# A change to a kernel

A Trainium2 kernel in raw Bass. Each change is traced through the code before it is run; then its result is given, and at the end why.

## The inputs

From the reference program:

~~~python
kernel_name = 'mk_macaron_d1_jaxref_r8_c8e35f'
_drawn_inputs = setup_inputs
def setup_inputs(seed: int=0):
    np.random.seed(seed)
    _w = jnp.asarray
    def _L0_attn_setup():
        import jax, jax.numpy as jnp
        import numpy as np
        DIM = 128
        def _circ_conv(x, key):
            D = x.shape[-1]
            return jnp.fft.irfft(jnp.fft.rfft(x, axis=-1) * jnp.fft.rfft(key), n=D, axis=-1)
        def _circ_corr(x, key):
            D = x.shape[-1]
            return jnp.fft.irfft(jnp.fft.rfft(x, axis=-1) * jnp.conj(jnp.fft.rfft(key)), n=D, axis=-1)
        key = jax.random.key(seed)
        k0, k1, k2 = jax.random.split(key, 3)
        B, T, D = (4, 256, DIM)
        x = jax.random.normal(k0, (B, T, D), dtype=jnp.float32)
        bind_key = jax.random.normal(k1, (D,), dtype=jnp.float32) * 0.02
        unbind_key = jax.random.normal(k2, (D,), dtype=jnp.float32) * 0.02
        gate = jnp.ones((1,), dtype=jnp.float32)
        decay = jnp.asarray(0.9, dtype=jnp.float32)
        return {'x': x, 'bind_key': bind_key, 'unbind_key': unbind_key, 'gate': gate, 'decay': decay}
    _L0_attn_in = _L0_attn_setup()
    def _L0_ffn_setup():
        import jax, jax.numpy as jnp
        import numpy as np
        B, T, C, H, E = (1, 32, 128, 256, 8)
        STD = 0.02
        key = jax.random.key(seed)
        ks = jax.random.split(key, 8)
        f32 = jnp.float32
        return {'x': jax.random.normal(ks[0], (B, T, C), f32), 'up': jax.random.normal(ks[1], (E, H, C), f32) * STD, 'gate': jax.random.normal(ks[2], (E, H, C), f32) * STD, 'down': jax.random.normal(ks[3], (E, C, H), f32) * STD, 'router': jax.random.normal(ks[4], (E, C), f32) * STD, 'w_up_s': jax.random.normal(ks[5], (H, C), f32) * STD, 'w_gate_s': jax.random.normal(ks[6], (H, C), f32) * STD, 'w_down_s': jax.random.normal(ks[7], (C, H), f32) * STD}
    _L0_ffn_in = _L0_ffn_setup()
    _d = {'L0_attn_x': _L0_attn_in['x'], 'L0_attn_bind_key': _L0_attn_in['bind_key'], 'L0_attn_unbind_key': _L0_attn_in['unbind_key'], 'L0_attn_gate': _L0_attn_in['gate'], 'L0_attn_decay': _L0_attn_in['decay'], 'L0_ffn_up': _L0_ffn_in['up'], 'L0_ffn_gate': _L0_ffn_in['gate'], 'L0_ffn_down': _L0_ffn_in['down'], 'L0_ffn_router': _L0_ffn_in['router'], 'L0_ffn_w_up_s': _L0_ffn_in['w_up_s'], 'L0_ffn_w_gate_s': _L0_ffn_in['w_gate_s'], 'L0_ffn_w_down_s': _L0_ffn_in['w_down_s']}
    _x0 = _d['L0_attn_x']
    _d['L0_attn_x'] = jax.random.normal(jax.random.fold_in(jax.random.key(seed), 1), (16, 256, 128), dtype=_x0.dtype)
    del _x0
    return _d
def setup_inputs(seed=0):
    import zlib
    import numpy as np
    out = dict(_drawn_inputs(seed))
    spreads = {}
    factors = {'L0_ffn_up': 8.0,
     'L0_ffn_gate': 8.0,
     'L0_ffn_down': 8.0,
     'L0_ffn_router': 8.0,
     'L0_ffn_w_up_s': 8.0,
     'L0_ffn_w_gate_s': 8.0,
     'L0_ffn_w_down_s': 8.0}
    for name, (base, spread) in spreads.items():
        noise = np.random.default_rng([zlib.crc32(name.encode()), seed]).standard_normal(out[name].shape)
        drawn = base * np.exp(spread * noise) if base else spread * noise
        out[name] = jnp.asarray(drawn.astype(out[name].dtype))
    for name, factor in factors.items():
        out[name] = (out[name] * factor).astype(out[name].dtype)
    return out
~~~

## The kernel

This version passes the check below. Parts that the changes do not touch are left out, as marked.

~~~python
from contextlib import ExitStack
import concourse.bass as bass
from concourse import mybir
ALU = mybir.AluOpType
ACT = mybir.ActivationFunctionType
AX = mybir.AxisListType
F32 = mybir.dt.float32
BF16 = mybir.dt.bfloat16
I32 = mybir.dt.int32
P = 128
C = 128
E = 8
SHARED = E
H = 256
HH = H // P
B, T = 16, 256
N = B * T
NT = N // P
TPG = 4
G = NT // TPG
GC = TPG * P
ROW = C + 4
CAP = N + P
X_LOADS = ((0, 1), (1, 2), (2, 4), (4, G))
NB = NT + E - 1
NBL = NB + 1
PADS_SP = 5
WR = 4
FETCH = 3
BU = 8
PAIRS = BU // 2
DUMP = N + E * P
EPS = 1e-05
LOADS = NBL // BU
ROUTE_STEPS = 7
RSTD_STEPS = 4
TAB_STEPS = 15
N_CONST = 10
N_TABLE_CONST = 6 + BU
def slot_blocks(s):
    return len(range(s, NB, BU))
def ahead(j, s):
    return not isinstance(j, int) or j * BU + s + 3 < NBL
def with_blocks(eng, step):
    for s in range(BU):
        step(0, s)
    with eng.Fori(1, NB // BU) as j:
        for s in range(BU):
            step(j, s)
    for b in range(NB // BU * BU, NB):
        step(b // BU, b % BU, more=b + 1 < NB)
def build(nc, x_in, gu_in, dn_in, router_in, bind_in, unbind_in, gate_in, decay_in, out):
    x_dram = x_in.rearrange("b t c -> (b t) c").rearrange("(i p) c -> p i c", p=P)
    out_dram = out.rearrange("b t c -> (b t) c").rearrange("(i p) c -> p i c", p=P)
    dispatched = nc.dram_tensor("dispatched", [E * CAP, ROW], F32, kind="Internal")
    returned = nc.dram_tensor("returned", [DUMP * (E + 1), C], F32, kind="Internal")
    returned_tiles = returned[0:N, :].rearrange("(i p) c -> p i c", p=P)
    with ExitStack() as ctx:
        def sb(name, shape, dt=F32):
            return ctx.enter_context(nc.sbuf_tensor(name, shape, dt))
        def sem(name):
            return ctx.enter_context(nc.semaphore(name))
        gu = sb("gu", [P, E + 1, 2 * H])
        dn = sb("dn", [P, E + 1, HH, C])
        routerT = sb("routerT", [P, E])
        ident = sb("ident", [P, P])
        before = sb("before", [P, P], BF16)
# ... lines 68 to 80 left out
        mix = sb("mix", [P, C])
        gate = sb("gate", [P, 1])
        decay = sb("decay", [P, 2])
        keep = sb("keep", [P, GC])
        xres = sb("xres", [P, NT, C])
        xn = sb("xn", [P, NT, ROW])
        xa = sb("xa", [P, 2 * TPG, C])
        back = sb("back", [P, NT, C])
        xnT = sb("xnT", [P, 2, GC])
        scanned = sb("scanned", [P, 2, GC])
        st = {k: sb("st_" + k, [P, TPG, 6]) for k in "fa"}
        mv = {k: sb("mv_" + k, [P, NT, 2]) for k in "fa"}
        var = {k: sb("var_" + k, [P, TPG]) for k in "fa"}
        mr = {k: sb("mr_" + k, [P, TPG]) for k in "fa"}
        scale = {k: sb("scale_" + k, [P, NT]) for k in "fa"}
# ... lines 96 to 131 left out
        bank = [ctx.enter_context(nc.psum_tensor(f"bank{i}", [P, GC], F32)) for i in range(8)]
        tp = {"f": bank[0], "a": bank[1]}
        rt = bank[2]
        o_ps = bank[3]
        g_ps, u_ps = [bank[4], bank[6]], [bank[5], bank[7]]
        LOG, RANK, TOT = slice(0, 32), slice(32, 64), slice(64, 64 + E)
# ... lines 138 to 149 left out
        xnT_ready = sem("xnT_ready")
# ... lines 151 to 155 left out
        gu_done = sem("gu_done")
        silu_done, mult_done = sem("silu_done"), sem("mult_done")
        down_done, half_done = sem("down_done"), sem("half_done")
# ... lines 159 to 161 left out
        x1_done, scan_done, mixed = sem("x1_done"), sem("scan_done"), sem("mixed")
        selfed, x2_done = sem("selfed"), sem("x2_done")
# ... lines 164 to 168 left out
        blk_gu, blk_silu, blk_mul = sem("blk_gu"), sem("blk_silu"), sem("blk_mul")
        blk_dn, blk_y = sem("blk_dn"), sem("blk_y")
        x3_done, stored = sem("x3_done"), sem("stored")
        block = ctx.enter_context(nc.Block())
        def tiles(buf, k):
            return buf[:, k * TPG:(k + 1) * TPG, :]
        def cols(buf, k):
            return buf[:, k * TPG:(k + 1) * TPG]
        def tile(buf, i):
            return buf[:, bass.ds(i, 1), :].rearrange("p a c -> p (a c)")
        def by_tile(ap):
            return ap.rearrange("p (t e) -> p t e", t=TPG)
        def valid(k):
            return 0 <= k < G
        def is_int(j):
            return isinstance(j, int)
        def steps(body, lag, ahead):
            for k in range(-ahead, G + lag):
                body(k)
        def expert_of(digits, b):
            return digits >> 3 * ((b - FETCH) % BU) & E - 1
        def load_digits(eng, i):
            return eng.value_load(tab_exp[0:1, bass.ds(i, 1)], min_val=0, max_val=E ** BU - 1)
        def send_pads(eng, experts):
            for e in experts:
                row = eng.value_load(pad_row[0:1, e:e + 1], min_val=0, max_val=E * CAP - P)
                eng.dma_start(dispatched[bass.ds(row, P), :], pads[:, e, :]).then_inc(pad_sent, 16)
        def stand(eng):
            eng.nop(nofuse=True)
        def wait_pos(eng, s, value):
            if not (isinstance(value, int) and value <= 0):
                eng.wait_ge(s, value)
        @block.sync
        def _(sp):
            def load_x(i):
                lo, hi = X_LOADS[i]
                sp.dma_start(xres[:, lo * TPG:hi * TPG, :], x_dram[:, lo * TPG:hi * TPG, :]).then_inc(x_in[i], 16)
            load_x(0)
            load_x(1)
            sp.dma_start(routerT[:], router_in).then_inc(small_in, 16)
            sp.dma_start(gu[:, SHARED, :], gu_in[:, SHARED, :]).then_inc(shared_in, 16)
            sp.dma_start(dn[:, SHARED, :, :], dn_in[:, SHARED, :, :]).then_inc(shared_in, 16)
            load_x(2)
            for key, hank in ((bind_in, hank_b), (unbind_in, hank_u)):
# ... lines 213 to 216 left out
            load_x(3)
            sp.dma_start(gu[:, 0:E, :], gu_in[:, 0:E, :]).then_inc(experts_in, 16)
            sp.dma_start(dn[:, 0:E, :, :], dn_in[:, 0:E, :, :]).then_inc(experts_in, 16)
            def block_row(b):
                return sp.value_load(tab_row[0:1, bass.ds(b, 1)], min_val=0, max_val=E * CAP - P)
            def load_block(f, j, s, row=None):
                b = j * BU + s
                wait_pos(sp, blk_turn, f * (NBL // 2) + (j - 1) * PAIRS + s // 2 + 1)
                stand(sp)
                first_use = isinstance(j, int) and j == 0
                wait_pos(sp, blk_tok, f * NB if first_use else f * NB + b - BU + 1)
                stand(sp)
                if row is None:
                    row = block_row(b)
                sp.dma_start(xs[:, s, :], dispatched[bass.ds(row, P), :]).then_inc(blk_in[s], 16)
            sp.wait_ge(table_const, N_TABLE_CONST)
            for f in range(2):
# ... lines 234 to 246 left out
                for k in range(G):
                    sp.dma_start(tiles(back, k), returned_tiles[:, k * TPG:(k + 1) * TPG, :]).then_inc(back_in[k], 16)
            sp.wait_ge(stored, 16 * G)
        @block.gpsimd
        def _(pool):
            chained = [0]
            small = dict(allow_small_or_imprecise_dtypes=True)
            def chain(ins):
                chained[0] += 1
                ins.then_inc(const_chain, 1)
                pool.wait_ge(const_chain, chained[0])
# ... lines 258 to 280 left out
            def scatter(f, k):
                pool.wait_ge(slotted, f * G + k + 1)
                for i in range(k * TPG, (k + 1) * TPG):
                    nc.gpsimd.indirect_dma_start(
                        dispatched[:, :], bass.IndirectOffsetOnAxis(slot[:, i:i + 1], 0),
                        xn[:, i, :], None, bounds_check=last_row).then_inc(sent, 16)
            def first_ffn(k):
                if valid(k + 2):
                    rstd("f", k + 2, k + 2)
                if valid(k):
                    scatter(0, k)
            def middle(k):
                if valid(k + 4):
                    rstd("a", k + 4, k + 4)
                if valid(k + 2):
                    rstd("f", G + k + 2, k + 2)
                if valid(k):
                    scatter(1, k)
            def experts(f):
                def tokens(j, s):
                    pool.wait_ge(blk_in[s], (f * LOADS + j + 1) * 16)
                    wait_pos(pool, blk_out[s], (f * slot_blocks(s) + j) * 16)
                    nc.gpsimd.tensor_tensor(token[:, s:s + 1], xs[:, s, C:C + 1].bitcast(I32),
                                            to_replica[:, bass.ds(j * BU + s, 1)], ALU.add).then_inc(blk_tok, 1)
                def send(j, s):
                    pool.wait_ge(blk_tok, f * NB + j * BU + s + 1)
                    pool.wait_ge(blk_y, f * NB + j * BU + s + 1)
                    stand(pool)
                    nc.gpsimd.indirect_dma_start(
                        returned[:, :], bass.IndirectOffsetOnAxis(token[:, s:s + 1], 0),
                        ey[:, s, :], None, bounds_check=last_back).then_inc(blk_out[s], 16)
                def step(j, s, more=True):
                    if more:
                        tokens(j + (s + 1) // BU, (s + 1) % BU)
                    send(j, s)
                pool.wait_ge(table_ready, f + 1)
                tokens(0, 0)
                with_blocks(pool, step)
# ... lines 319 to 339 left out
            chain(nc.gpsimd.memset(pads[:], 0.0))
            nc.gpsimd.iota(pads[:, :, C:C + 1].bitcast(I32), [[P, E], [0, 1]], base=N, channel_multiplier=1,
                           **small).then_inc(table_const, 1)
            for k in range(1, G):
                first_ffn(k)
            experts(0)
            steps(middle, 0, 4)
            experts(1)
        @block.scalar
        def _(act):
            def norm(kind, n, k, dst, at):
                act.wait_ge(rstd_done[kind], (n + 1) * RSTD_STEPS)
                for t in range(TPG):
                    i = k * TPG + t
                    last = nc.scalar.activation(dst[:, at * TPG + t, 0:C], xres[:, i, :], ACT.Identity,
                                                bias=shift[kind][:, i:i + 1], scale=scale[kind][:, i:i + 1])
                last.then_inc(normed[kind], 1)
            def add_self(k):
                act.wait_ge(normed["a"], k + 1)
                for i in range(k * TPG, (k + 1) * TPG):
                    last = nc.scalar.activation(xres[:, i, :], xres[:, i, :], ACT.Identity,
                                                bias=shift["a"][:, i:i + 1], scale=scale_more[:, i:i + 1])
                last.then_inc(selfed, 1)
            def evac_rows(n):
                act.wait_ge(turned["f"], n + 1)
                wait_pos(act, gu_done, (n - 1) * HH)
                nc.scalar.activation(xnT[:, n % 2, :], tp["f"][:], ACT.Copy).then_inc(xnT_ready, 1)
            def silu_half(n, h):
                act.wait_ge(gu_done, n * HH + h + 1)
                wait_pos(act, mult_done, (n - 1) * HH + h + 1)
                nc.scalar.activation(sg[:, h, :], g_ps[h][:], ACT.Silu).then_inc(silu_done, 1)
            def front(f, k):
                n = f * G + k
                if valid(k):
                    evac_rows(n)
                if f == 1 and valid(k + 2):
                    add_self(k + 2)
                if valid(k + 1):
                    norm("f", n + 1, k + 1, xn, k + 1)
                if valid(k - 1):
                    silu_half(n - 1, 0)
                if f == 1 and valid(k + 3):
                    wait_pos(act, turned["a"], k + 2)
                    norm("a", k + 3, k + 3, xa, (k + 3) % 2)
                if valid(k - 1):
                    silu_half(n - 1, 1)
                if k == G - 1:
                    act.wait_ge(pads_at, f + 1)
                    send_pads(act, range(PADS_SP, E))
            def experts(f):
                def evac_pair(j, pair):
                    act.wait_ge(blk_turn, f * LOADS * PAIRS + j * PAIRS + pair + 1)
                    n = j * BU + pair * 2 - 2
                    wait_pos(act, blk_gu, f * NB if isinstance(n, int) and n < 2 else f * NB + n)
                    nc.scalar.activation(xsT[:, pair % 2, :, :],
                                         bank[pair % 2][:, 0:2 * P].rearrange("p (s c) -> p s c", s=2),
                                         ACT.Copy).then_inc(blk_xT, 1)
                def silu(b, r):
                    act.wait_ge(blk_gu, f * NB + b + 1)
                    wait_pos(act, blk_mul, f * NB + b - WR + 1)
                    nc.scalar.activation(eg[:, r, :], bank[4 + r][:, 0:H], ACT.Silu).then_inc(blk_silu, 1)
                def copy_up(b, r, e):
                    wait_pos(act, blk_gu, f * NB + b - WR + 1)
                    stand(act)
                    nc.scalar.activation(wgu[:, r, :], tile(gu, e), ACT.Copy).then_inc(blk_wgu, 1)
                def step(j, s, more=True):
                    b = j * BU + s
                    if s == 0:
                        digits[0] = load_digits(act, j + 1)
                    if more:
                        silu(b + 1, (s + 1) % WR)
                    if is_int(j) and b == 0:
                        evac_pair(0, 1)
                    if not is_int(j) or b + FETCH < NB:
                        copy_up(b + FETCH, (s + FETCH) % WR, expert_of(digits[0], s + FETCH))
                    if s % 2 and ahead(j, s):
                        evac_pair(j + (s + 3) // BU, (s + 3) % BU // 2)
                wait_pos(act, blk_gu, f * NB)
                act.wait_ge(experts_in, 16 * 2)
                act.wait_ge(table_ready, f + 1)
                digits = [load_digits(act, 0)]
                for b in range(FETCH):
                    copy_up(b, b, expert_of(digits[0], b))
                evac_pair(0, 0)
                silu(0, 0)
                with_blocks(act, step)
            def first_ffn(k):
                front(0, k)
                if k == 0:
                    act.wait_ge(small_in, 16 * 5)
                    nc.scalar.activation(decay[:, 1:2], decay[:, 0:1], ACT.Tanh, scale=0.5).then_inc(tanh_done, 1)
            steps(first_ffn, 1, 1)
            experts(0)
            steps(lambda k: front(1, k), 1, 3)
            experts(1)
            for k in range(G):
                act.wait_ge(x3_done, k + 1)
                act.dma_start(out_dram[:, k * TPG:(k + 1) * TPG, :], tiles(xres, k)).then_inc(stored, 16)
        @block.vector
        def _(dve):
            def stats_of(kind, n, k):
                wait_pos(dve, stats[kind], n)
                for t in range(TPG):
                    moments(kind, k, t)
                aggregate(kind, n, k)
            def moments(kind, k, t):
                nc.vector.bn_stats(st[kind][:, t, :], xres[:, k * TPG + t, :]).then_inc(bn_done[kind], 1)
            def aggregate(kind, n, k):
                dve.wait_ge(bn_done[kind], (n + 1) * TPG)
                for t in range(TPG):
                    last = nc.vector.bn_aggr(mv[kind][:, k * TPG + t, :], st[kind][:, t, :])
                last.then_inc(stats[kind], 1)
            def add_half(k, what, done):
                nc.vector.scalar_tensor_tensor(out=tiles(xres, k), in0=what, scalar=0.5, in1=tiles(xres, k),
                                               op0=ALU.mult, op1=ALU.add).then_inc(done, 1)
            def add_back(f, k, done):
                dve.wait_ge(back_in[k], 16 * (f + 1))
                add_half(k, tiles(back, k), done)
            def scan(k):
                dve.wait_ge(turned["a"], k + 1)
                wait_pos(dve, mixed, k - 1)
                nc.vector.tensor_tensor_scan(scanned[:, k % 2, :], keep[:], tp["a"][:], 0.0, ALU.mult,
                                             ALU.add).then_inc(scan_done, 1)
            def add_retrieved(k):
                dve.wait_ge(mixed, k + 1)
                dve.wait_ge(selfed, k + 1)
                nc.vector.tensor_tensor(tiles(xres, k), by_tile(o_ps[:]), tiles(xres, k), ALU.add).then_inc(x2_done, 1)
                dve.wait_ge(x2_done, k + 1)
            def mult(n, h):
                dve.wait_ge(silu_done, n * HH + h + 1)
                wait_pos(dve, down_done, n - 1)
                nc.vector.tensor_tensor(hs[:, n % 2, h, :], sg[:, h, :], u_ps[h][:], ALU.mult).then_inc(mult_done, 1)
            def add_shared(n, k):
                dve.wait_ge(down_done, n + 1)
                add_half(k, by_tile(o_ps[:]), half_done)
            def choose(n, q, kind, m, k):
                step = [0]
                def link(ins):
                    step[0] += 1
                    ins.then_inc(route, 1)
                    if valid(k) and step[0] <= TPG:
                        moments(kind, k, step[0] - 1)
                    dve.wait_ge(route, n * ROUTE_STEPS + step[0])
                lg, pr, one = by_tile(rt[:, LOG]), by_tile(prefer[:]), chosen[:, q, 0:TPG, :]
                dve.wait_ge(logits, n + 1)
                wait_pos(dve, route, n * ROUTE_STEPS)
                if valid(k):
                    wait_pos(dve, stats[kind], m)
                link(nc.vector.tensor_reduce(top[:], lg, AX.X, ALU.max))
                link(nc.vector.tensor_tensor(cand[:], lg, top[:].unsqueeze(2).to_broadcast([P, TPG, E]), ALU.is_ge))
                link(nc.vector.tensor_tensor(cand[:], cand[:], pr, ALU.mult))
                link(nc.vector.tensor_reduce(first[:], cand[:], AX.X, ALU.max))
                link(nc.vector.tensor_tensor(one, pr, first[:].unsqueeze(2).to_broadcast([P, TPG, E]), ALU.is_equal))
                with nc.allow_low_precision("whole numbers up to NT"):
                    nc.vector.tensor_reduce(chosen[:, 1 - q, TPG, :], chosen[:, q, :, :].rearrange("p t e -> p e t"),
                                            AX.X, ALU.add).then_inc(route, 1)
                if valid(k):
                    aggregate(kind, m, k)
            def place_rows(n, k, q):
                dve.wait_ge(ranked, n + 1)
                wait_pos(dve, slotted, n)
                nc.vector.tensor_tensor(place[:], by_tile(rt[:, RANK]), chosen[:, q, 0:TPG, :],
                                        ALU.mult).then_inc(route, 1)
                if valid(k - 1):
                    mult(n - 1, 1)
                dve.wait_ge(route, (n + 1) * ROUTE_STEPS)
                with nc.allow_low_precision("whole numbers"):
                    nc.vector.tensor_reduce(cols(slot, k), place[:], AX.X, ALU.add).then_inc(slotted, 1)
            def front(f, k):
                n, q = f * G + k, k % 2
                kind, later = ("f", k + 2) if f == 0 else ("a", k + 4)
                if f == 0 and valid(later):
                    load = [i for i, (lo, hi) in enumerate(X_LOADS) if lo <= later < hi][0]
                    dve.wait_ge(x_in[load], 16)
                if valid(k):
                    choose(n, q, kind, later, later)
                elif valid(later):
                    stats_of(kind, later, later)
                if k == G:
                    tables()
                if valid(k - 1):
                    mult(n - 1, 0)
                if f == 1 and valid(k + 2):
                    add_retrieved(k + 2)
                    stats_of("f", n + 2, k + 2)
                if valid(k):
                    place_rows(n, k, q)
                elif valid(k - 1):
                    mult(n - 1, 1)
                if k == G - 1:
                    pads_behind(f)
                if k == G + 1:
                    first_weights(f)
                if valid(k - 2):
                    add_shared(n - 2, k - 2)
                if k == G - 1:
                    block_experts()
            def middle(k):
                if valid(k + 2):
                    scan(k + 2)
                if valid(k + 4):
                    add_back(0, k + 4, x1_done)
                    dve.wait_ge(x1_done, k + 5)
                front(1, k)
            def pads_behind(f):
                dve.wait_ge(totals, f + 1)
                if f == 0:
                    dve.wait_ge(table_const, N_TABLE_CONST)
                wait_pos(dve, table_ready, f)
                nc.vector.tensor_tensor(pad_row[:], rt[:, TOT], pad_base[:], ALU.add).then_inc(pads_at, 1)
            tab_steps = [0]
            def link(ins):
                tab_steps[0] += 1
                ins.then_inc(tabs, 1)
                dve.wait_ge(tabs, tab_steps[0])
            def block_experts():
                tot = rt[:, TOT]
                link(nc.vector.tensor_scalar(n_up[:], tot, float(P - 1), None, ALU.add))
                link(nc.vector.tensor_scalar(n_blk[:], n_up[:], P.bit_length() - 1, None, ALU.logical_shift_right))
                link(nc.vector.tensor_copy(blk[:], n_blk[:]))
                link(nc.vector.tensor_tensor(blk_upto[:], upto[:], blk[:].unsqueeze(1).to_broadcast([P, E, E]),
                                             ALU.mult))
                link(nc.vector.tensor_reduce(blk_end[:], blk_upto[:], AX.X, ALU.add))
                link(nc.vector.tensor_scalar(last_blk[:], blk_end[:, E - 1:E], -1.0, None, ALU.add))
                link(nc.vector.tensor_scalar(real_blk[:], block_no[:], last_blk[:], None, ALU.min))
                link(nc.vector.tensor_tensor(past[:], real_blk[:].unsqueeze(2).to_broadcast([P, NBL, E]),
                                             blk_end[:].unsqueeze(1).to_broadcast([P, NBL, E]), ALU.is_ge))
                link(nc.vector.tensor_reduce(blk_exp[:, BU - FETCH:BU - FETCH + NBL], past[:], AX.X, ALU.add))
                link(nc.vector.tensor_scalar(unused[:], blk[:], float(-P), float(CAP), ALU.mult, ALU.add))
            def tables():
                link(nc.vector.tensor_tensor(past_n[:], past[:], unused[:].unsqueeze(1).to_broadcast([P, NBL, E]),
                                             ALU.mult))
                link(nc.vector.tensor_reduce(blk_from[:], past_n[:], AX.X, ALU.add))
                link(nc.vector.scalar_tensor_tensor(out=to_replica[:], in0=real_blk[:], scalar=float(-DUMP),
                                                    in1=block_dump[:], op0=ALU.mult, op1=ALU.add))
                link(nc.vector.tensor_tensor(packed[:], blk_exp[:].rearrange("p (j s) -> p j s", s=BU),
                                             digit[:].unsqueeze(1).to_broadcast([P, LOADS + 1, BU]), ALU.mult))
                with nc.allow_low_precision("whole numbers below 2 ** 24"):
                    link(nc.vector.tensor_reduce(tab_exp[:], packed[:], AX.X, ALU.add))
                nc.vector.scalar_tensor_tensor(out=tab_row[:], in0=real_blk[:], scalar=float(P), in1=blk_from[:],
                                               op0=ALU.mult, op1=ALU.add).then_inc(table_ready, 1)
            def copy_down(f, b, r, e):
                wait_pos(dve, blk_dn, f * NB + b - WR + 1)
                stand(dve)
                nc.vector.tensor_copy(wdn[:, r, :], tile(dn[:].rearrange("p e h c -> p e (h c)"),
                                                         e)).then_inc(blk_wdn, 1)
            def first_weights(f):
                wait_pos(dve, blk_dn, f * NB)
                dve.wait_ge(experts_in, 16 * 2)
                dve.wait_ge(table_ready, f + 1)
                digits = load_digits(dve, 0)
                for b in range(FETCH):
                    copy_down(f, b, b, expert_of(digits, b))
            def experts(f):
                def mul(b, r):
                    dve.wait_ge(blk_silu, f * NB + b + 1)
                    wait_pos(dve, blk_dn, f * NB + b - WR + 1)
                    nc.vector.tensor_tensor(eh[:, r, :], eg[:, r, :], bank[4 + r][:, H:2 * H],
                                            ALU.mult).then_inc(blk_mul, 1)
                def evac_y(j, s):
                    dve.wait_ge(blk_dn, f * NB + j * BU + s + 1)
                    wait_pos(dve, blk_out[s], 16 * (f * slot_blocks(s) + j))
                    nc.vector.tensor_copy(ey[:, s, :], bank[2 + s % 2][:, 0:C]).then_inc(blk_y, 1)
                def step(j, s, more=True):
                    b = j * BU + s
                    if s == 0:
                        digits[0] = load_digits(dve, j + 1)
                    if more:
                        mul(b + 1, (s + 1) % WR)
                    if not is_int(j) or b > 1:
                        evac_y(j + (s - 2) // BU, (s - 2) % BU)
                    if not is_int(j) or b + FETCH < NB:
                        copy_down(f, b + FETCH, (s + FETCH) % WR, expert_of(digits[0], s + FETCH))
                digits = [None]
                mul(0, 0)
                with_blocks(dve, step)
                for b in range(NB - 2, NB):
                    evac_y(b // BU, b % BU)
            def prepare_attention():
                dve.wait_ge(mix_raw, 1)
                nc.vector.tensor_scalar(mix[:], tp["a"][:, 0:C], gate[:], None, ALU.mult).then_inc(setup, 1)
                dve.wait_ge(tanh_done, 1)
                nc.vector.tensor_scalar(decay[:, 0:1], decay[:, 1:2], 0.5, 0.5, ALU.mult, ALU.add).then_inc(setup, 1)
                nc.vector.memset(keep[:], 1.0).then_inc(setup, 1)
                dve.wait_ge(setup, 3)
                nc.vector.tensor_scalar(keep[:], keep[:], decay[:, 0:1], None, ALU.mult).then_inc(setup, 1)
                dve.wait_ge(setup, 4)
                nc.vector.memset(keep[:].rearrange("p (b t) -> p b t", t=T)[:, :, 0], 0.0).then_inc(setup, 1)
                dve.wait_ge(setup, 5)
            def first_ffn(k):
                front(0, k)
                if k == 0:
                    prepare_attention()
            steps(first_ffn, 2, 2)
            nc.vector.memset(chosen[:, 0, TPG, :], 0.0).then_inc(setup, 1)
            experts(0)
            steps(middle, 2, 4)
            experts(1)
            for k in range(G):
                add_back(1, k, x3_done)
        @block.tensor
        def _(pe):
            def turn(kind, n, src, at, free):
                pe.wait_ge(normed[kind], n + 1)
                wait_pos(pe, free, n)
                for t in range(TPG):
                    last = nc.tensor.transpose(tp[kind][:, t * P:(t + 1) * P], src[:, at * TPG + t, 0:C], ident[:])
                last.then_inc(turned[kind], 1)
            def gate_up(n, h):
                pe.wait_ge(xnT_ready, n + 1)
                wait_pos(pe, mult_done, (n - 1) * HH + h + 1)
                for ps, at in ((g_ps[h], h * P), (u_ps[h], H + h * P)):
                    last = nc.tensor.matmul(ps[:], gu[:, SHARED, at:at + P], xnT[:, n % 2, :], start=True, stop=True)
                last.then_inc(gu_done, 1)
            def down(n):
                pe.wait_ge(mult_done, (n + 1) * HH)
                for t in range(TPG):
                    for h in range(HH):
                        last = nc.tensor.matmul(o_ps[:, t * C:(t + 1) * C], hs[:, n % 2, h, t * P:(t + 1) * P],
                                                dn[:, SHARED, h, :], start=(h == 0), stop=(h == HH - 1))
                last.then_inc(down_done, 1)
            def front(f, k):
                n, q = f * G + k, k % 2
                if valid(k - 1):
                    gate_up(n - 1, 0)
                if valid(k):
                    pe.wait_ge(xnT_ready, n + 1)
                    wait_pos(pe, route, n * ROUTE_STEPS)
                    for t in range(TPG):
                        last = nc.tensor.matmul(rt[:, t * E:(t + 1) * E], xnT[:, q, t * P:(t + 1) * P], routerT[:],
                                                start=True, stop=True)
                    last.then_inc(logits, 1)
                if valid(k + 1):
                    turn("f", n + 1, xn, k + 1, xnT_ready)
                if f == 1 and valid(k + 2):
                    pe.wait_ge(scan_done, k + 3)
                    if valid(k - 3):
                        pe.wait_ge(half_done, n - 2)
                    for t in range(TPG):
                        last = nc.tensor.matmul(o_ps[:, t * C:(t + 1) * C], scanned[:, q, t * P:(t + 1) * P],
                                                mix[:], start=True, stop=True)
                    last.then_inc(mixed, 1)
                if valid(k - 1):
                    gate_up(n - 1, 1)
                if valid(k):
                    pe.wait_ge(route, n * ROUTE_STEPS + ROUTE_STEPS - 1)
                    if k == G - 1:
                        count_all()
                    ranks = by_tile(rt[:, RANK])
                    nc.tensor.matmul(ranks, before[:], chosen[:, q, 0:TPG, :], start=True, stop=False)
                    for t in range(TPG - 1):
                        nc.tensor.matmul(ranks[:, t + 1:TPG, :], ones[:],
                                         chosen[:, q, t:t + 1, :].to_broadcast([P, TPG - 1 - t, E]),
                                         start=False, stop=False)
                    nc.tensor.matmul(ranks, ones[:], chosen[:, q, TPG:TPG + 1, :].to_broadcast([P, TPG, E]),
                                     start=False, stop=False)
                    nc.tensor.matmul(ranks, ones[:], region[:].unsqueeze(1).to_broadcast([P, TPG, E]),
                                     start=False, stop=True).then_inc(ranked, 1)
                if valid(k - 2):
                    if f == 1 and valid(k + 2):
                        pe.wait_ge(x2_done, k + 3)
                    else:
                        wait_pos(pe, half_done, n - 2)
                    down(n - 2)
                if f == 1 and valid(k + 3):
                    turn("a", k + 3, xa, 1 - q, scan_done)
            def count_all():
                nc.tensor.matmul(rt[:, TOT], ones[:], chosen[:, G % 2, TPG, :], start=True,
                                 stop=True).then_inc(totals, 1)
            def experts(f):
                def turn_pair(j, pair):
                    n = f * LOADS * PAIRS + j * PAIRS + pair
                    wait_pos(pe, blk_xT, n - 1)
                    for s in (2 * pair, 2 * pair + 1):
                        pe.wait_ge(blk_in[s], (f * LOADS + j + 1) * 16)
                        last = nc.tensor.transpose(bank[pair % 2][:, s % 2 * P:(s % 2 + 1) * P], xs[:, s, 0:C],
                                                   ident[:])
                    last.then_inc(blk_turn, 1)
                def gate_up_block(j, s):
                    b = j * BU + s
                    pe.wait_ge(blk_xT, f * LOADS * PAIRS + j * PAIRS + s // 2 + 1)
                    pe.wait_ge(blk_wgu, f * NB + b + 1)
                    wait_pos(pe, blk_mul, f * NB + b - WR + 1)
                    for i in range(2 * HH):
                        last = nc.tensor.matmul(bank[4 + s % WR][:, i * P:(i + 1) * P],
                                                wgu[:, s % WR, i * P:(i + 1) * P], xsT[:, s // 2 % 2, s % 2, :],
                                                start=True, stop=True)
                    last.then_inc(blk_gu, 1)
                def down_block(b, s):
                    pe.wait_ge(blk_mul, f * NB + b + 1)
                    pe.wait_ge(blk_wdn, f * NB + b + 1)
                    wait_pos(pe, blk_y, f * NB + b - 1)
                    for h in range(HH):
                        last = nc.tensor.matmul(bank[2 + s % 2][:, 0:C], eh[:, s % WR, h * P:(h + 1) * P],
                                                wdn[:, s % WR, h * C:(h + 1) * C],
                                                start=(h == 0), stop=(h == HH - 1))
                    last.then_inc(blk_dn, 1)
                def step(j, s, more=True):
                    if more:
                        gate_up_block(j + (s + 1) // BU, (s + 1) % BU)
                    if is_int(j) and j * BU + s == 0:
                        turn_pair(0, 1)
                    else:
                        down_block(j * BU + s - 1, (s - 1) % BU)
                    if s % 2 and ahead(j, s):
                        turn_pair(j + (s + 3) // BU, (s + 3) % BU // 2)
                pe.wait_ge(table_ready, f + 1)
                turn_pair(0, 0)
                pe.wait_ge(half_done, (f + 1) * G)
                gate_up_block(0, 0)
                with_blocks(pe, step)
                down_block(NB - 1, (NB - 1) % BU)
            pe.wait_ge(const_made, N_CONST)
            pe.wait_ge(small_in, 16 * 5)
            nc.tensor.matmul(tp["a"][:, 0:C], hank_u[:], hank_b[:], start=True, stop=True).then_inc(mix_raw, 1)
            pe.wait_ge(shared_in, 16 * 2)
            steps(lambda k: front(0, k), 2, 1)
            pe.wait_ge(setup, 1)
            experts(0)
            pe.wait_ge(setup, 6)
            steps(lambda k: front(1, k), 2, 3)
            experts(1)
def kernel(L0_attn_x, L0_attn_bind_key, L0_attn_unbind_key, L0_attn_gate, L0_attn_decay, L0_ffn_up, L0_ffn_gate,
           L0_ffn_down, L0_ffn_router, L0_ffn_w_up_s, L0_ffn_w_gate_s, L0_ffn_w_down_s):
    import numpy as np
    import concourse.bacc as bacc
    from concourse.bass_utils import run_bass_kernel_spmd
    def a(x):
        return np.asarray(x)
    gates = np.concatenate([a(L0_ffn_gate), a(L0_ffn_w_gate_s)[None]], 0)
    ups = np.concatenate([a(L0_ffn_up), a(L0_ffn_w_up_s)[None]], 0)
    gu = np.concatenate([gates, ups], 1).transpose(2, 0, 1)
    downs = np.concatenate([a(L0_ffn_down), a(L0_ffn_w_down_s)[None]], 0)
    dn = downs.reshape(E + 1, C, HH, P).transpose(3, 0, 2, 1)
    arrays = {
        "x": a(L0_attn_x),
        "gu": gu,
        "dn": dn,
        "router": a(L0_ffn_router).T,
        "bind": np.concatenate([a(L0_attn_bind_key)] * 2),
        "unbind": np.concatenate([a(L0_attn_unbind_key)] * 2),
        "gate": a(L0_attn_gate).reshape(1),
        "decay": a(L0_attn_decay).reshape(1),
    }
    arrays = {name: np.ascontiguousarray(v) for name, v in arrays.items()}
    nc = bacc.Bacc("TRN2", target_bir_lowering=False, num_devices=1)
    ins = [nc.dram_tensor("in_" + name, v.shape, mybir.dt.from_np(v.dtype), kind="ExternalInput").ap()
           for name, v in arrays.items()]
    out = nc.dram_tensor("out", (B, T, C), F32, kind="ExternalOutput").ap()
    build(nc, *ins, out)
    r = run_bass_kernel_spmd(nc, [{"in_" + name: v for name, v in arrays.items()}], core_ids=[0])
    return r.results[0]["out"]
~~~

## The check

Each version is built for the chip and then run in the instruction-level simulator with its race detector on. The run must end, and the outputs must be finite and agree with the reference within bounds. A version can fail by a data race, a semaphore race, a deadlock, NaN or inf, wrong values, a read of memory that it has not written, or a refusal by the build. The simulator fills memory that was never written with NaN and refuses most reads of bytes that still belong to an earlier tile.

## Change 1, to the kernel above

~~~diff
--- before.py
+++ after.py
@@ -32,6 +32,9 @@
 DUMP = N + E * P
 EPS = 1e-05
 LOADS = NBL // BU
+PARTS = HH + 1
+PER_STEP = 2
+LATE = PARTS * (G - 1)
 ROUTE_STEPS = 7
 RSTD_STEPS = 4
 TAB_STEPS = 15
@@ -86,7 +89,7 @@
         xn = sb("xn", [P, NT, ROW])
         xa = sb("xa", [P, 2 * TPG, C])
         back = sb("back", [P, NT, C])
-        xnT = sb("xnT", [P, 2, GC])
+        xnT = sb("xnT", [P, G, GC])
         scanned = sb("scanned", [P, 2, GC])
         st = {k: sb("st_" + k, [P, TPG, 6]) for k in "fa"}
         mv = {k: sb("mv_" + k, [P, NT, 2]) for k in "fa"}
@@ -182,9 +185,13 @@
             return 0 <= k < G
         def is_int(j):
             return isinstance(j, int)
-        def steps(body, lag, ahead):
-            for k in range(-ahead, G + lag):
+        def steps(body, ahead):
+            for k in range(-ahead, G):
                 body(k)
+        def parts_at(k, i):
+            return [PER_STEP * (k - 1) + i] if 1 <= k < G else []
+        EARLY = range(PER_STEP * (G - 1), LATE)
+        LAST = range(LATE, PARTS * G)
         def expert_of(digits, b):
             return digits >> 3 * ((b - FETCH) % BU) & E - 1
         def load_digits(eng, i):
@@ -343,7 +350,7 @@
             for k in range(1, G):
                 first_ffn(k)
             experts(0)
-            steps(middle, 0, 4)
+            steps(middle, 4)
             experts(1)
         @block.scalar
         def _(act):
@@ -362,8 +369,12 @@
                 last.then_inc(selfed, 1)
             def evac_rows(n):
                 act.wait_ge(turned["f"], n + 1)
-                wait_pos(act, gu_done, (n - 1) * HH)
-                nc.scalar.activation(xnT[:, n % 2, :], tp["f"][:], ACT.Copy).then_inc(xnT_ready, 1)
+                wait_pos(act, gu_done, (n - G + 1) * HH)
+                nc.scalar.activation(xnT[:, n % G, :], tp["f"][:], ACT.Copy).then_inc(xnT_ready, 1)
+            def shared(f, j):
+                g, part = divmod(j, PARTS)
+                if part < HH:
+                    silu_half(f * G + g, part)
             def silu_half(n, h):
                 act.wait_ge(gu_done, n * HH + h + 1)
                 wait_pos(act, mult_done, (n - 1) * HH + h + 1)
@@ -376,13 +387,13 @@
                     add_self(k + 2)
                 if valid(k + 1):
                     norm("f", n + 1, k + 1, xn, k + 1)
-                if valid(k - 1):
-                    silu_half(n - 1, 0)
+                for j in parts_at(k, 0):
+                    shared(f, j)
                 if f == 1 and valid(k + 3):
                     wait_pos(act, turned["a"], k + 2)
                     norm("a", k + 3, k + 3, xa, (k + 3) % 2)
-                if valid(k - 1):
-                    silu_half(n - 1, 1)
+                for j in parts_at(k, 1):
+                    shared(f, j)
                 if k == G - 1:
                     act.wait_ge(pads_at, f + 1)
                     send_pads(act, range(PADS_SP, E))
@@ -428,10 +439,18 @@
                 if k == 0:
                     act.wait_ge(small_in, 16 * 5)
                     nc.scalar.activation(decay[:, 1:2], decay[:, 0:1], ACT.Tanh, scale=0.5).then_inc(tanh_done, 1)
-            steps(first_ffn, 1, 1)
+            steps(first_ffn, 1)
+            for j in EARLY:
+                shared(0, j)
             experts(0)
-            steps(lambda k: front(1, k), 1, 3)
+            for j in LAST:
+                shared(0, j)
+            steps(lambda k: front(1, k), 3)
+            for j in EARLY:
+                shared(1, j)
             experts(1)
+            for j in LAST:
+                shared(1, j)
             for k in range(G):
                 act.wait_ge(x3_done, k + 1)
                 act.dma_start(out_dram[:, k * TPG:(k + 1) * TPG, :], tiles(xres, k)).then_inc(stored, 16)
@@ -454,6 +473,7 @@
                                                op0=ALU.mult, op1=ALU.add).then_inc(done, 1)
             def add_back(f, k, done):
                 dve.wait_ge(back_in[k], 16 * (f + 1))
+                dve.wait_ge(half_done, f * G + k + 1)
                 add_half(k, tiles(back, k), done)
             def scan(k):
                 dve.wait_ge(turned["a"], k + 1)
@@ -463,8 +483,15 @@
             def add_retrieved(k):
                 dve.wait_ge(mixed, k + 1)
                 dve.wait_ge(selfed, k + 1)
-                nc.vector.tensor_tensor(tiles(xres, k), by_tile(o_ps[:]), tiles(xres, k), ALU.add).then_inc(x2_done, 1)
+                nc.vector.tensor_tensor(tiles(xres, k), by_tile(tp["a"][:]), tiles(xres, k),
+                                        ALU.add).then_inc(x2_done, 1)
                 dve.wait_ge(x2_done, k + 1)
+            def shared(f, j):
+                g, part = divmod(j, PARTS)
+                if part < HH:
+                    mult(f * G + g, part)
+                else:
+                    add_shared(f * G + g, g)
             def mult(n, h):
                 dve.wait_ge(silu_done, n * HH + h + 1)
                 wait_pos(dve, down_done, n - 1)
@@ -500,8 +527,6 @@
                 wait_pos(dve, slotted, n)
                 nc.vector.tensor_tensor(place[:], by_tile(rt[:, RANK]), chosen[:, q, 0:TPG, :],
                                         ALU.mult).then_inc(route, 1)
-                if valid(k - 1):
-                    mult(n - 1, 1)
                 dve.wait_ge(route, (n + 1) * ROUTE_STEPS)
                 with nc.allow_low_precision("whole numbers"):
                     nc.vector.tensor_reduce(cols(slot, k), place[:], AX.X, ALU.add).then_inc(slotted, 1)
@@ -515,25 +540,24 @@
                     choose(n, q, kind, later, later)
                 elif valid(later):
                     stats_of(kind, later, later)
-                if k == G:
-                    tables()
-                if valid(k - 1):
-                    mult(n - 1, 0)
+                for j in parts_at(k, 0):
+                    shared(f, j)
                 if f == 1 and valid(k + 2):
                     add_retrieved(k + 2)
                     stats_of("f", n + 2, k + 2)
                 if valid(k):
                     place_rows(n, k, q)
-                elif valid(k - 1):
-                    mult(n - 1, 1)
                 if k == G - 1:
                     pads_behind(f)
-                if k == G + 1:
-                    first_weights(f)
-                if valid(k - 2):
-                    add_shared(n - 2, k - 2)
-                if k == G - 1:
-                    block_experts()
+                for j in parts_at(k, 1):
+                    shared(f, j)
+            def before_experts(f):
+                block_experts()
+                tables()
+                for j in EARLY:
+                    if j == EARLY[-1]:
+                        first_weights(f)
+                    shared(f, j)
             def middle(k):
                 if valid(k + 2):
                     scan(k + 2)
@@ -604,10 +628,10 @@
                     b = j * BU + s
                     if s == 0:
                         digits[0] = load_digits(dve, j + 1)
+                    if not is_int(j) or b > 1:
+                        evac_y(j + (s - 2) // BU, (s - 2) % BU)
                     if more:
                         mul(b + 1, (s + 1) % WR)
-                    if not is_int(j) or b > 1:
-                        evac_y(j + (s - 2) // BU, (s - 2) % BU)
                     if not is_int(j) or b + FETCH < NB:
                         copy_down(f, b + FETCH, (s + FETCH) % WR, expert_of(digits[0], s + FETCH))
                 digits = [None]
@@ -630,11 +654,17 @@
                 front(0, k)
                 if k == 0:
                     prepare_attention()
-            steps(first_ffn, 2, 2)
+            steps(first_ffn, 2)
+            before_experts(0)
             nc.vector.memset(chosen[:, 0, TPG, :], 0.0).then_inc(setup, 1)
             experts(0)
-            steps(middle, 2, 4)
+            for j in LAST:
+                shared(0, j)
+            steps(middle, 4)
+            before_experts(1)
             experts(1)
+            for j in LAST:
+                shared(1, j)
             for k in range(G):
                 add_back(1, k, x3_done)
         @block.tensor
@@ -645,14 +675,22 @@
                 for t in range(TPG):
                     last = nc.tensor.transpose(tp[kind][:, t * P:(t + 1) * P], src[:, at * TPG + t, 0:C], ident[:])
                 last.then_inc(turned[kind], 1)
-            def gate_up(n, h):
+            def shared(f, j):
+                g, part = divmod(j, PARTS)
+                n = f * G + g
+                if part < HH:
+                    gate_up(n, g, part)
+                else:
+                    down(n)
+            def gate_up(n, g, h):
                 pe.wait_ge(xnT_ready, n + 1)
                 wait_pos(pe, mult_done, (n - 1) * HH + h + 1)
                 for ps, at in ((g_ps[h], h * P), (u_ps[h], H + h * P)):
-                    last = nc.tensor.matmul(ps[:], gu[:, SHARED, at:at + P], xnT[:, n % 2, :], start=True, stop=True)
+                    last = nc.tensor.matmul(ps[:], gu[:, SHARED, at:at + P], xnT[:, g, :], start=True, stop=True)
                 last.then_inc(gu_done, 1)
             def down(n):
                 pe.wait_ge(mult_done, (n + 1) * HH)
+                wait_pos(pe, half_done, n)
                 for t in range(TPG):
                     for h in range(HH):
                         last = nc.tensor.matmul(o_ps[:, t * C:(t + 1) * C], hs[:, n % 2, h, t * P:(t + 1) * P],
@@ -660,27 +698,25 @@
                 last.then_inc(down_done, 1)
             def front(f, k):
                 n, q = f * G + k, k % 2
-                if valid(k - 1):
-                    gate_up(n - 1, 0)
+                for j in parts_at(k, 0):
+                    shared(f, j)
                 if valid(k):
                     pe.wait_ge(xnT_ready, n + 1)
                     wait_pos(pe, route, n * ROUTE_STEPS)
                     for t in range(TPG):
-                        last = nc.tensor.matmul(rt[:, t * E:(t + 1) * E], xnT[:, q, t * P:(t + 1) * P], routerT[:],
+                        last = nc.tensor.matmul(rt[:, t * E:(t + 1) * E], xnT[:, k, t * P:(t + 1) * P], routerT[:],
                                                 start=True, stop=True)
                     last.then_inc(logits, 1)
+                if f == 1 and valid(k + 2):
+                    pe.wait_ge(scan_done, k + 3)
+                    for t in range(TPG):
+                        last = nc.tensor.matmul(tp["a"][:, t * C:(t + 1) * C], scanned[:, q, t * P:(t + 1) * P],
+                                                mix[:], start=True, stop=True)
+                    last.then_inc(mixed, 1)
+                for j in parts_at(k, 1):
+                    shared(f, j)
                 if valid(k + 1):
                     turn("f", n + 1, xn, k + 1, xnT_ready)
-                if f == 1 and valid(k + 2):
-                    pe.wait_ge(scan_done, k + 3)
-                    if valid(k - 3):
-                        pe.wait_ge(half_done, n - 2)
-                    for t in range(TPG):
-                        last = nc.tensor.matmul(o_ps[:, t * C:(t + 1) * C], scanned[:, q, t * P:(t + 1) * P],
-                                                mix[:], start=True, stop=True)
-                    last.then_inc(mixed, 1)
-                if valid(k - 1):
-                    gate_up(n - 1, 1)
                 if valid(k):
                     pe.wait_ge(route, n * ROUTE_STEPS + ROUTE_STEPS - 1)
                     if k == G - 1:
@@ -695,14 +731,8 @@
                                      start=False, stop=False)
                     nc.tensor.matmul(ranks, ones[:], region[:].unsqueeze(1).to_broadcast([P, TPG, E]),
                                      start=False, stop=True).then_inc(ranked, 1)
-                if valid(k - 2):
-                    if f == 1 and valid(k + 2):
-                        pe.wait_ge(x2_done, k + 3)
-                    else:
-                        wait_pos(pe, half_done, n - 2)
-                    down(n - 2)
                 if f == 1 and valid(k + 3):
-                    turn("a", k + 3, xa, 1 - q, scan_done)
+                    turn("a", k + 3, xa, 1 - q, x2_done)
             def count_all():
                 nc.tensor.matmul(rt[:, TOT], ones[:], chosen[:, G % 2, TPG, :], start=True,
                                  stop=True).then_inc(totals, 1)
@@ -745,20 +775,30 @@
                         turn_pair(j + (s + 3) // BU, (s + 3) % BU // 2)
                 pe.wait_ge(table_ready, f + 1)
                 turn_pair(0, 0)
-                pe.wait_ge(half_done, (f + 1) * G)
+                pe.wait_ge(half_done, f * G + LATE // PARTS)
                 gate_up_block(0, 0)
                 with_blocks(pe, step)
                 down_block(NB - 1, (NB - 1) % BU)
+                pe.wait_ge(blk_mul, (f + 1) * NB)
+                pe.wait_ge(blk_y, (f + 1) * NB)
             pe.wait_ge(const_made, N_CONST)
             pe.wait_ge(small_in, 16 * 5)
             nc.tensor.matmul(tp["a"][:, 0:C], hank_u[:], hank_b[:], start=True, stop=True).then_inc(mix_raw, 1)
             pe.wait_ge(shared_in, 16 * 2)
-            steps(lambda k: front(0, k), 2, 1)
+            steps(lambda k: front(0, k), 1)
+            for j in EARLY:
+                shared(0, j)
             pe.wait_ge(setup, 1)
             experts(0)
+            for j in LAST:
+                shared(0, j)
             pe.wait_ge(setup, 6)
-            steps(lambda k: front(1, k), 2, 3)
+            steps(lambda k: front(1, k), 3)
+            for j in EARLY:
+                shared(1, j)
             experts(1)
+            for j in LAST:
+                shared(1, j)
 def kernel(L0_attn_x, L0_attn_bind_key, L0_attn_unbind_key, L0_attn_gate, L0_attn_decay, L0_ffn_up, L0_ffn_gate,
            L0_ffn_down, L0_ffn_router, L0_ffn_w_up_s, L0_ffn_w_gate_s, L0_ffn_w_down_s):
     import numpy as np
~~~

### Trace

1. Hunks in order.
- Constants: `PARTS` = 3, `PER_STEP` = 2, `LATE` = 21. With G = 8, `EARLY` is 14..20 and `LAST` is 21..23.
- `xnT`: 2 slots become 8.
- `steps` loses its lag; `parts_at(k, i)` gives j = 2(k-1)+i for k = 1..7.
- Pool: only the call of `steps`.
- ACT: `evac_rows` uses slot n % 8 and a new `gu_done` value; silu halves follow j; `EARLY` and `LAST` loops surround `experts`.
- DVE: `add_back` waits `half_done`; `add_retrieved` reads bank 1; mult and add follow j; tables move to `before_experts`; `evac_y` goes before `mul`.
- PE: shared parts follow j; the mix matmul writes bank 1; `turn("f")` moves later; `turn("a")` waits `x2_done`; experts wait `half_done` f*8+7 and end with `blk_mul` and `blk_y` waits.

2. `xnT` grows from 4 KiB to 16 KiB per partition. The whole sum cannot be formed because declarations are left out. The large printed buffers (gu 18 KiB, dn 9, xres 16, xn 16.5, back 16, xnT 16) take about 92 KiB, against roughly 208 KiB usable. A refusal for space is unlikely, though not excluded.

3. Is a slot of `xnT` overwritten too soon? `evac_rows(8)` writes slot 0 after `gu_done` >= 2, which is both halves of n = 0. n = 15 waits 16, both halves of n = 7, issued in `LAST` of f = 0. The router matmul, the other reader, precedes those halves on PE. The Trainium skill (TensorE) states that matmuls complete in program order. For n <= 7 the value is not positive and each slot is fresh. Readers use `xnT[:, k, ...]` and `xnT[:, g, ...]`, equal to n % 8.

4. f = 0 by hand.
- k = 1: PE does gate_up(0,0), logits, gate_up(0,1), turn 2, ranks. DVE does choose, mult(0,0), place_rows, mult(0,1). ACT's norm for group 2 precedes its silus, so turn 2 and `ranked` do not depend on mult(0,1).
- k = 2: down(0) needs `mult_done` 2, already given at k = 1; gate_up(1,0) needs 1.
- k = 3: gate_up(1,1) needs 2; logits; then down(1) needs 4. mult(1,1) is DVE's i = 0 part, behind choose(3), whose logits PE has issued, and before place_rows(3). No circle forms.
- k = 4 has halves (2,0), (2,1), and k = 5 has down(2), gate_up(3,0), so the pattern has period three.
- k = 7: j = 12, 13 are the halves of group 4. ACT then waits `pads_at`, which DVE gives before its own j = 13; silu(4,1) is already behind ACT. Every j from 0 to 23 occurs once on PE and DVE, and ACT skips part 2.

5. Do the shared buffers keep their guards? `hs[:, n % 2]` is guarded by `down_done` >= n-1. `sg` and banks 4 to 7 are guarded by `mult_done`. Bank 3: down(n) now has `wait_pos(pe, half_done, n)`, so add n-1 has finished reading. Each guard stands.

6. Entering experts. DVE runs block_experts, tables, j = 14..19, then first_weights, then add 6. first_weights needs `blk_dn` f*39, `experts_in` and its own `table_ready`; none needs `half_done`. PE does j = 14..20, waits `table_ready`, turns pair 0, then waits `half_done` f*8+7. That means adds 0..6 are done, hence bank 3 and banks 4 to 7 have no readers left. Does bank 2 still have DVE reading `rt[:, TOT]`? Those links precede `table_ready`, for which PE waits before any block matmul. The tables still take 10 + 5 linked steps, and `tab_exp` is ready before the final `table_ready` increment.

7. Does `evac_y` before `mul` starve PE? At DVE step b, evac_y(b-2) needs down_block(b-2), issued in PE step b-1. That needs mul(b-2), done in DVE step b-3; copy_down(b-2), done in step b-5; and evac_y(b-4). PE's preceding gate_up_block(b) needs mul(b-4). ACT feeds that through copy_up(b), which waits `blk_gu` up to block b-4 only. `blk_out[s]` concerns a block eight earlier. For b = 2, down_block(0) needs mul(0), issued before the loop. At b = 38 no mul follows, and the tail evacuates 37 and 38. It is live throughout.

8. Leaving experts. `LAST` writes banks 4 to 7 and then 3. PE has waited `blk_mul` (f+1)*39 and `blk_y` (f+1)*39, so all mul and evac_y reads are over; ACT's silu reads precede the muls. mult(7,h) needs `down_done` 6 and silus from gate_up(7,h), which needs `mult_done` 13 or 14. down(7) waits `mult_done` 16 and `half_done` 7. The next router write to bank 2 follows the same `blk_y` wait. Banks 0 and 1 are closed by the last gate_up_block's wait for `blk_xT` 20.

9. Bank 1 in f = 1, the riskiest sharing. For group g: turn a(g), scan(g) reads, mix matmul writes, add_retrieved(g) reads, turn a(g+1) writes. The matmul waits `scan_done` k+3 = g+1. DVE waits `mixed` g+1. The next turn passes `x2_done` as `free` with n = g+1, hence >= g+1. All three edges exist. Slot `1 - q` at k = -3 is 0, which ACT filled with (k+3) % 2 = 0. `scanned` slot g % 2 is guarded by `mixed` >= g-1. After group 7, bank 1 is next used by expert turns, behind later route waits that follow add_retrieved(7).

10. Does this tighter chain close a circle?
- k = -2: scan(0), mix 0, add_retrieved(0), then turn a 1. ACT's add_self(0) needs only norm a 0.
- k = -1: scan(1) needs turn a 1, released by `x2_done` 1. PE mixes group 1 before turn f 8. ACT's norm f 8 needs stats from DVE k = -2.
- k = 0: scan(2) needs turn a 2, released by `x2_done` 2; choose(8) needs logits; add_retrieved(2) needs mix 2, issued before turn f 9 and ranks.
- k = 3: mix 5 precedes down(9), whose mult(9,1) is before DVE's add_retrieved(5).
- k = 7: no mix or a-turn remains.
The body of rstd is left out, but Pool's order of calls is unchanged and its stats are produced earlier in each case.

11. `xres` updates. add_retrieved ends in an `x2_done` wait before stats and add_shared. Shared adds for group 7 now fall after experts(0), so is the following add_back a same-engine read of an unfinished write? `dve.wait_ge(half_done, f * G + k + 1)` closes it for both passes. The norm reads of a group precede its down matmul through `normed`, `turned` and `xnT_ready`. `setup` still reaches 6, and the memset of `chosen[:, 0, TPG, :]` comes after DVE has waited `totals`.

12. Names and rules: gate_up takes three arguments at its only call, `steps` two at every printed call, and `ahead` as a parameter shadows only inside `steps`. The vector add has one PSUM input; the matmul output is one 512-column bank.

13. No fault is found. The riskiest new access is the mix result in bank 1 beside scan and turn, closed by `turn("a", k + 3, xa, 1 - q, x2_done)` together with the `scan_done` wait. What remains is the unseen space total and the left-out lines; a pass is expected.

Verdict before the run: it passes the check (chance of passing: 88 in 100).

### Result

The version passed the check.

## Why change 1 passed

A near version failed with a data race:

~~~text
RaceCondition: Single-core race (core 0)
READ(xres) without proper synchronization with prior op WRITE(xres) which is DVE instruction #666, but this READ is only synchronized with DVE instructions through #665.
Prior Instruction I-4990 : DVE TensorScalarPtr wait:S[down_done]>=16 out=[dt.float32@xres_set+3584:[[4096, 128], [1, 512]]] in=[dt.float32@bank3_set:[[512, 128], [1, 512]], 0.5, dt.float32@xres_set+3584:[[4096, 128], [1, 512]]] op0=AluOpType.mult reverse0=False op1=AluOpType.add reverse1=False apply_transpose=False is_tensor_scalar_addr=False is_scalar_tensor_tensor=True is_tensor_tensor_scan=False negate_second_output=False  update:S[half_done]++1
[cut]
~~~

From that version to this one:

~~~diff
--- before.py
+++ after.py
@@ -474,4 +474,5 @@
             def add_back(f, k, done):
                 dve.wait_ge(back_in[k], 16 * (f + 1))
+                dve.wait_ge(half_done, f * G + k + 1)
                 add_half(k, tiles(back, k), done)
             def scan(k):
~~~

The easiest place to break was the last shared add. Before the change PE waited `pe.wait_ge(half_done, (f + 1) * G)` before the block matmuls, so every shared add had finished before anything DVE took from the experts. The change lowers that wait to `f * G + LATE // PARTS`, which is 15 for f = 1, and moves group 7's add into `LAST`, after `experts(1)`. DVE then runs `add_back(1, k, x3_done)`. For group 7 it reads `xres`, which `add_shared` has just updated, and `back_in[7]` says nothing about that add.

The line `dve.wait_ge(half_done, f * G + k + 1)` supplies the order: 16 for f = 1, k = 7. The near version differs only by lacking it. Its message names the prior write: `wait:S[down_done]>=16` is n = 15, offset 3584 is 7 * 512, group 7, and it increments `half_done`. The reader is cut off; by the code it is likely `add_back(1, 7)`.

The deciding rule, that DVE program order does not order this read, comes from the message. The Trainium skill's VectorE page agrees that a same-engine read-after-write needs a semaphore, but measured that one intervening DVE op removes the stale read. Seven `add_back` ops stand between here, so chip harm is doubtful and not run.

Elsewhere, bank 1 is kept by `scan_done`, `mixed` and `x2_done`.

The trace in hindsight. The forecast was right. Step 11 decided it: it asked whether `add_back` reads an unfinished group 7 add and closed that with the very line the near version lacks. Step 13 nevertheless ranked bank 1 as the riskiest access.

One statement in step 10 is false: "its stats are produced earlier in each case". The `stats_of("f", n + 2, k + 2)` call keeps its place after `add_retrieved`, and the "a" statistics of pass 1 now come behind an added `half_done` wait in `add_back`. The order still holds, since pass 0's adds 0 to 6 finish before its block matmuls and group 7's add needs nothing from pass 1.

The result settles the open doubts of step 2 about space and step 10 about the left-out rstd, as far as this check goes.

To carry over. When a wait for a whole pass is lowered and the last read-modify-write moves behind a later phase, check that a wait that covers that write, such as one on its own increment, or an explicit drain stands before the next same-engine reader of those bytes, at the last group of the last pass.
